# A change to a kernel

A Trainium2 kernel in Tile for eight cores. Each change is traced through the code before it is run; then its result is given, and at the end why.

## The inputs

From the reference program:

~~~python
kernel_name = 'mk_prb_d1_jaxref_r4_b1caac'
_drawn_inputs = setup_float32
def setup_float32(seed: int=0):
    np.random.seed(seed)
    _w = jnp.asarray
    def _L0_attn_setup():
        import jax, jax.numpy as jnp
        import numpy as np
        H = 16
        G = 16
        R = 4
        WIN = 64
        NEG = -1000000000.0
        key = jax.random.key(0)
        ks = jax.random.split(key, 9)
        dm, D = (256, 256 // H)
        s = 0.02
        return {'x': jax.random.normal(ks[0], (1, 512, dm), dtype=jnp.float32), 'Wq': jax.random.normal(ks[1], (dm, dm), dtype=jnp.float32) * s, 'Wk': jax.random.normal(ks[2], (dm, dm), dtype=jnp.float32) * s, 'Wv': jax.random.normal(ks[3], (dm, dm), dtype=jnp.float32) * s, 'Wo': jax.random.normal(ks[4], (dm, dm), dtype=jnp.float32) * s, 'Wck': jax.random.normal(ks[5], (G * D, D), dtype=jnp.float32) * s, 'Wcv': jax.random.normal(ks[6], (G * D, D), dtype=jnp.float32) * s, 'Wg': jax.random.normal(ks[7], (D, 3), dtype=jnp.float32) * s, 'bg': jnp.zeros((3,), dtype=jnp.float32)}
    _L0_attn_in = _L0_attn_setup()
    def _L0_ffn_setup():
        import jax, jax.numpy as jnp
        import numpy as np
        E = 8
        K = 2
        CAP_FACTOR = 1.0
        key = jax.random.key(0)
        k0, k1, k2, k3 = jax.random.split(key, 4)
        B, S, M, H = (4, 512, 256, 1024)
        x = jax.random.normal(k0, (B, S, M), jnp.float32)
        wg = jax.random.normal(k1, (M, E), jnp.float32) * 0.02
        w1 = jax.random.normal(k2, (E, M, H), jnp.float32) * 0.02
        b1 = jnp.zeros((E, H), jnp.float32)
        w2 = jax.random.normal(k3, (E, H, M), jnp.float32) * 0.02
        b2 = jnp.zeros((E, M), jnp.float32)
        return {'x': x, 'wg': wg, 'w1': w1, 'b1': b1, 'w2': w2, 'b2': b2}
    _L0_ffn_in = _L0_ffn_setup()
    _d = {'L0_attn_x': _L0_attn_in['x'], 'L0_attn_Wq': _L0_attn_in['Wq'], 'L0_attn_Wk': _L0_attn_in['Wk'], 'L0_attn_Wv': _L0_attn_in['Wv'], 'L0_attn_Wo': _L0_attn_in['Wo'], 'L0_attn_Wck': _L0_attn_in['Wck'], 'L0_attn_Wcv': _L0_attn_in['Wcv'], 'L0_attn_Wg': _L0_attn_in['Wg'], 'L0_attn_bg': _L0_attn_in['bg'], 'L0_ffn_wg': _L0_ffn_in['wg'], 'L0_ffn_w1': _L0_ffn_in['w1'], 'L0_ffn_b1': _L0_ffn_in['b1'], 'L0_ffn_w2': _L0_ffn_in['w2'], 'L0_ffn_b2': _L0_ffn_in['b2']}
    _x0 = _d['L0_attn_x']
    _d['L0_attn_x'] = jax.random.normal(jax.random.fold_in(jax.random.key(0), 1), (4, 2048, 256), dtype=_x0.dtype)
    del _x0
    return _d
def setup_float32(seed=0):
    import zlib
    import numpy as np
    out = dict(_drawn_inputs(seed))
    spreads = {'L0_attn_bg': (0.0, 0.8), 'L0_ffn_b1': (0.0, 0.8), 'L0_ffn_b2': (0.0, 0.53)}
    factors = {'L0_attn_Wq': 8.0,
     'L0_attn_Wk': 8.0,
     'L0_attn_Wv': 6.656,
     'L0_attn_Wo': 6.631,
     'L0_attn_Wck': 8.0,
     'L0_attn_Wcv': 8.0,
     'L0_attn_Wg': 8.0,
     'L0_ffn_w1': 3.087}
    for name, (base, spread) in spreads.items():
        noise = np.random.default_rng([zlib.crc32(name.encode()), seed]).standard_normal(out[name].shape)
        drawn = base * np.exp(spread * noise) if base else spread * noise
        out[name] = jnp.asarray(drawn.astype(out[name].dtype))
    for name, factor in factors.items():
        out[name] = (out[name] * factor).astype(out[name].dtype)
    return out
def setup_inputs():
    return {k: jnp.asarray(v).astype(jnp.bfloat16) for k, v in setup_float32(0).items()}
~~~

## The kernel

This version passes the check below. Parts that the changes do not touch are left out, as marked.

~~~python
import contextlib
import numpy as np
import ml_dtypes
import concourse.bass as bass
from concourse import mybir
from concourse.kernels.custom_comms import mesh as cc_mesh
F32 = mybir.dt.float32
BF = mybir.dt.bfloat16
U32 = mybir.dt.uint32
I32 = mybir.dt.int32
AF = mybir.ActivationFunctionType
OP = mybir.AluOpType
AX = mybir.AxisListType
T, DM, NH, G, NB = 2048, 256, 16, 16, 128
NT, NJ = 16, 4
NEG = -1.0e9
BIG = 1.0e9
NTOK, NTT = 1024, 8
NE, HID, NS = 8, 1024, 24
CAP = 2048.0
OVER = 300
WB = 2
VW = 288
CQ, CWG, CW3, CK, CV, NW = 0, 256, 264, 272, 528, 784
def input_shard_spec():
    return {"L0_attn_x": (("core_a", "core_b"), None, None)}
def _consts():
# ... lines 28 to 51 left out
    bf["iota"] = np.tile(np.arange(128)[None, :], (128, 1))
    bf["pidx"] = np.tile(p[:, None], (1, 24))
    bf["tidx"] = np.tile(np.repeat(np.arange(8), 2)[None, :], (128, 1))
    bf["m128"] = np.tile(128.0 * np.arange(24)[None, :], (128, 1))
    bf["lt8"] = np.tile((np.arange(8)[:, None] > np.arange(8)[None, :]).reshape(1, 64), (128, 1))
    bf["eye8"] = np.tile(np.eye(8).reshape(1, 64), (128, 1))
# ... lines 58 to 61 left out
    return bf
def _consts_h(hh):
    bf = {}
    p = np.arange(128)
    t = 128 * hh + p
    b = np.arange(16)
    bf["cdiag"] = np.where(t[:, None] < 16 * (b[None, :] + 1), NEG, 0.0)
# ... lines 69 to 71 left out
    bf["z0"] = (t >= 16)[:, None]
    bf["caus"] = np.where((p[:, None] > p[None, :]) & (hh == 0), -BIG, 0.0)
    bf["hv"] = np.full((128, 1), float(hh))
    q = np.arange(512)
    tq = 256 * (q // 128) + 128 * hh + q % 128
    cm0 = np.zeros((128, 512))
    cm1 = np.zeros((128, 512))
# ... lines 79 to 86 left out
def _pack(bf):
    offs, cols = {}, 0
    for k, a in bf.items():
        offs[k] = (cols, a.shape[1])
        cols += a.shape[1]
    blob = np.zeros((128, cols), dtype=ml_dtypes.bfloat16)
    for k, a in bf.items():
        blob[:, offs[k][0] : offs[k][0] + offs[k][1]] = np.asarray(a, dtype=np.float32).astype(ml_dtypes.bfloat16)
    return blob, offs, cols
def _order_weights():
    w = np.zeros((64, 8 * 8), dtype=ml_dtypes.bfloat16)
    for c in range(8):
        for m in range(8):
            key = (c // 2, 2 * m + c % 2)
            for r in range(8):
                for m2 in range(8):
                    w[r * 8 + m2, c * 8 + m] = (r // 2, 2 * m2 + r % 2) < key
    return w
def kernel(tc, ins, outs):
    nc = tc.nc
    V, S, PE, PO, SY = nc.vector, nc.scalar, nc.tensor, nc.gpsimd, nc.sync
# ... lines 108 to 115 left out
    with contextlib.ExitStack() as es:
        cp = es.enter_context(tc.sbuf_pool(name="const", bufs=1))
        wp = es.enter_context(tc.sbuf_pool(name="work", bufs=2))
# ... lines 119 to 122 left out
        dr = es.enter_context(tc.tile_pool(name="dram", bufs=1, space=bass.MemoryType.DRAM))
        sp = es.enter_context(tc.sbuf_pool(name="setup", bufs=1))
        pid = SY.partition_id()
        hh = pid % 2
        xo = cp.tile([128, NTT, DM], BF, name="xo")
        xv = x_d[0].rearrange("(m u p) d -> u p m d", u=2, p=128)
        xs = {}
        def load_x(j, eng):
            xs[j] = sp.tile([128, 4, DM], BF, name="xs", tag="xs", bufs=2)
            eng.dma_start(out=xs[j][:], in_=x_d[0, 512 * j : 512 * (j + 1), :].rearrange("(n p) d -> p n d", p=128))
        load_x(0, S)
        SY.dma_start(out=xo[:], in_=xv[bass.ds(hh, 1)].rearrange("u p m d -> p (u m) d"))
        wall = sp.tile([128, 2, NW], BF, name="wall", tag="a4", bufs=1)
        S.dma_start(out=wall[:, :, CK : CK + 256], in_=ins["L0_attn_Wk"][:, :].rearrange("(k p) c -> p k c", p=128))
        cb = cp.tile([128, ncol], BF, name="cb")
        PO.dma_start(out=cb[:], in_=blob_d[:, :])
        def C(k):
            o, n = offs[k]
            return cb[:, o : o + n]
        load_x(1, SY)
        S.dma_start(out=wall[:, :, CQ : CQ + 256], in_=ins["L0_attn_Wq"][:, :].rearrange("(k p) c -> p k c", p=128))
        SY.dma_start(out=wall[:, :, CV : CV + 256], in_=ins["L0_attn_Wv"][:, :].rearrange("(k p) c -> p k c", p=128))
        S.dma_start(out=wall[:, :, CWG : CWG + 8], in_=ins["L0_ffn_wg"][:, :].rearrange("(k p) c -> p k c", p=128))
        chb = cp.tile([128, nch], BF, name="chb")
        SY.dma_start(out=chb[:], in_=blobh_d[:, bass.ds(hh * nch, nch)])
        def CH(k):
            o, n = offh[k]
            return chb[:, o : o + n]
        wct = sp.tile([16, 2, 16, 16], BF, name="wct")
        for i, nm in enumerate(("L0_attn_Wck", "L0_attn_Wcv")):
            PO.dma_start(out=wct[:, i], in_=ins[nm][:, :].rearrange("(g d) c -> d g c", d=16))
        wgt = cp.tile([16, 3], BF, name="wgt")
        PO.dma_start(out=wgt[:], in_=ins["L0_attn_Wg"][:, :])
        bg = cp.tile([1, 3], BF, name="bg")
        PO.dma_start(out=bg[:], in_=ins["L0_attn_bg"][:].unsqueeze(0))
        wo = cp.tile([128, 2, 256], BF, name="wo")
        S.dma_start(out=wo[:], in_=ins["L0_attn_Wo"][:, :].rearrange("(k p) c -> p k c", p=128))
        b1s = cp.tile([8, HID], BF, name="b1s")
        b2s = cp.tile([8, DM], BF, name="b2s")
        PO.dma_start(out=b1s[:], in_=ins["L0_ffn_b1"][:, :])
        PO.dma_start(out=b2s[:], in_=ins["L0_ffn_b2"][:, :])
        oww = cp.tile([64, 8], BF, name="oww")
        SY.dma_start(out=oww[:], in_=ow_d[:, bass.ds(pid * 8, 8)])
        ident = C("ident")
        mbd = C("mbd")
        ka = cp.tile([128, 4, 128 + T], BF, name="ka")
        vA = cp.tile([128, NT + 1, VW], BF, name="vA")
        vcA = cp.tile([128, VW], BF, name="vcA")
        kcbd = cp.tile([128, 4, 4, NB], BF, name="kcbd")
        qtm = cp.tile([128, NTT, NH, 16], BF, name="qtm")
        lgt = cp.tile([128, NTT, 11], F32, name="lgt")
        gtb = cp.tile([128, 3, NTT], F32, name="gtb")
        cmb = [cp.tile([128, 4, 128], BF, name=f"cmb{u}") for u in range(2)]
        rmx = cp.tile([128, 8], F32, name="rmx")
        om = [cp.tile([128, 4, 256], BF, name=f"om{u}") for u in range(2)]
        z0f = cp.tile([128, 2], F32, name="z0f")
        epsc = cp.tile([128, 1], F32, name="epsc")
        V.memset(epsc[:], 1e-5)
        PO.memset(vA[:, 0, :], 0.0)
        PO.memset(vA[:, 1:, 272:VW], 0.0)
        PO.memset(vA[:, 1:, 0:272].rearrange("p a (h e) -> p a h e", e=17)[:, :, :, 16:17], 1.0)
        PO.memset(vcA[:], 0.0)
        PO.memset(vcA[:, 0:272].rearrange("p (h e) -> p h e", e=17)[:, :, 16:17], 1.0)
        PO.memset(ka[:, :, 0:128], 0.0)
        mv = sp.tile([128, NT, 2], F32, name="mv")
        rs = sp.tile([128, NT], F32, name="rs")
        rsb = sp.tile([128, 2, NT], BF, name="rsb")
        mvo = cp.tile([128, NTT, 2], F32, name="mvo")
        rso = cp.tile([128, NTT], F32, name="rso")
        xT = {}
        def stats(src, dst, i):
            st = wp.tile([128, 6], F32, name="st", tag="st", bufs=4)
            V.bn_stats(st[:], src)
            V.bn_aggr(dst[:, i, :], st[:])
        def transpose4(src, key, ev=None):
            dst = xT[key] = sp.tile([128, 2, 512], BF, name="xT", tag="xT", bufs=3)
            tp = ps_m.tile([128, 2, 512], BF, name="tp", tag="m")
            for i in range(4):
                for k in range(2):
                    PE.transpose(tp[:, k, 128 * i : 128 * i + 128], src[:, i, 128 * k : 128 * k + 128], ident)
            if ev is None:
                S.activation(dst[:], tp[:], AF.Copy)
            else:
                V.tensor_copy(dst[:], tp[:])
        def rstd(dst, src, sl):
            S.activation(dst[:, sl], src[:, sl, 1], AF.Sqrt, bias=epsc[:])
            V.reciprocal(dst[:, sl], dst[:, sl])
        def xstat(j):
            if j >= 2:
                load_x(j, SY)
            for i in range(4):
                stats(xs[j][:, i, :], mv, 4 * j + i)
            sl = slice(4 * j, 4 * j + 4)
            rstd(rs, mv, sl)
            V.tensor_copy(rsb[:, 0, sl], rs[:, sl])
            V.tensor_tensor(rsb[:, 1, sl], rs[:, sl], rsb[:, 0, sl], OP.subtract)
            dm = wp.tile([128, 2, 2], F32, name="dm", tag="dm", bufs=2)
            dr_ = wp.tile([128, 2], F32, name="dr_", tag="dr_", bufs=2)
            mvv = mv[:, sl, :].rearrange("p (m u) c -> p u m c", u=2)
            rsv = rs[:, sl].rearrange("p (m u) -> p u m", u=2)
            osl = slice(2 * j, 2 * j + 2)
            V.tensor_tensor(dr_[:], rsv[:, 1], rsv[:, 0], OP.subtract)
            V.scalar_tensor_tensor(rso[:, osl], dr_[:], z0f[:, 1:2], rsv[:, 0], OP.mult, OP.add)
            V.tensor_tensor(dm[:], mvv[:, 1], mvv[:, 0], OP.subtract)
            V.scalar_tensor_tensor(mvo[:, osl, :], dm[:], z0f[:, 1:2], mvv[:, 0], OP.mult, OP.add)
        V.tensor_copy(z0f[:, 0:1], CH("z0"))
        V.tensor_copy(z0f[:, 1:2], CH("hv"))
        whl = [sp.tile([128, 2, n], BF, name=f"whl{u}") for u, n in enumerate((NW, CV))]
        def centre(c0, n):
            pwm = ps_m.tile([128, 512], F32, name="pwm", tag="m")
            for k in range(2):
                PE.matmul(pwm[:, 0:n], C("mean"), wall[:, k, c0 : c0 + n], start=(k == 0), stop=(k == 1))
            wcen = sp.tile([128, 2, 512], F32, name="wcen", tag="kkB", bufs=1)
            V.tensor_tensor(wcen[:, :, 0:n], wall[:, :, c0 : c0 + n],
                            pwm[:, 0:n].unsqueeze(1).to_broadcast([128, 2, n]), OP.subtract)
            V.tensor_copy(whl[0][:, :, c0 : c0 + n], wcen[:, :, 0:n])
            nl = 256 if c0 == CK else n
            PO.tensor_tensor(whl[1][:, :, c0 : c0 + nl], wcen[:, :, 0:nl], whl[0][:, :, c0 : c0 + nl], OP.subtract)
# ... lines 241 to 245 left out
        wav = sp.tile([128, 2, 16], F32, name="wav")
        wavb = sp.tile([128, 2, 16], BF, name="wavb")
        wavT = sp.tile([16, 256], BF, name="wavT")
        V.tensor_reduce(wav[:], wall[:, :, CQ : CQ + 256].rearrange("p k (h d) -> p k d h", d=16), AX.X, OP.add)
        V.tensor_scalar(wavb[:], wav[:], 1.0 / 16.0, None, OP.mult)
        tpw = ps_m.tile([128, 1024], BF, name="tpw", tag="m")
# ... lines 252 to 254 left out
        pw3 = ps_m.tile([128, 512], F32, name="pw3", tag="m")
# ... lines 256 to 261 left out
        bdk = sp.tile([128, 16, 8, 16], BF, name="bdk")
        bdv = sp.tile([128, 16, 8, 16], BF, name="bdv", tag="a4", bufs=1)
        pwc = ps_m.tile([128, 2, 256], F32, name="pwc", tag="m")
        for i in range(2):
            PE.matmul(pwc[:, i, :], C("rep")[0:16, :], wct[:, i].rearrange("p g c -> p (g c)"), start=True, stop=True)
        wc8 = sp.tile([128, 2, 16, 16], BF, name="wc8")
        S.activation(wc8[:].rearrange("p i g c -> p i (g c)"), pwc[:], AF.Copy)
        mbf = sp.tile([128, 2, 8], F32, name="mbf")
# ... lines 270 to 276 left out
        zlf = cp.tile([128, 2], F32, name="zlf")
        V.tensor_copy(zlf[:], C("zlo"))
        kmx = cp.tile([8, NJ], F32, name="kmx")
        qmx = cp.tile([128, 2], F32, name="qmx")
        kq = cp.tile([128, 2, 2], BF, name="kq")
        V.memset(kq[:], 0.0)
        shift = cp.tile([128, 2], F32, name="shift")
        def qproj(m):
            pq = ps_m.tile([128, 512], F32, name="pq", tag="m")
            ops = [(u, k) for u in range(2) for k in range(2)]
            for ix, (u, k) in enumerate(ops):
                PE.matmul(pq[:, 0:267], xT[f"o{m // 4}"][:, k, 128 * (m % 4) : 128 * (m % 4) + 128], whl[u][:, k, 0:267],
                          start=(ix == 0), stop=(ix == 3))
            V.tensor_scalar(qtm[:, m].rearrange("p h d -> p (h d)"), pq[:, 0:256], rso[:, m : m + 1], None, OP.mult)
            V.tensor_scalar(lgt[:, m, :], pq[:, 256:267], rso[:, m : m + 1], None, OP.mult)
        def qbound(g, late_=False):
            sq = sp.tile([128, 4, NH, 16], BF, name="sqq", tag="s2", bufs=2)
            src = qtm[:, 4 * g : 4 * g + 4]
            if late_:
                PO.tensor_tensor(sq[:], src, src, OP.mult)
            else:
                S.activation(sq[:], src, AF.Square)
            q2 = sp.tile([128, 64], F32, name="q2n", tag="q2n", bufs=1)
            V.tensor_reduce(q2[:], sq[:].rearrange("p i h d -> p (i h) d"), AX.X, OP.add)
            V.tensor_reduce(qmx[:, g : g + 1], q2[:], AX.X, OP.max)
        def kshift(g):
            V.tensor_copy(kq[:, g, 0:1], qmx[:, g : g + 1])
            kmm = cp.tile([8, 1], F32, name=f"kmm{g}")
            V.tensor_reduce(kmm[:], kmx[:, 0 : 2 * g + 2], AX.X, OP.max)
            V.tensor_copy(kq[0:8, g, 1:2], kmm[:])
            tk = ps_m.tile([128, 1024], BF, name="tk", tag="m")
            for u in range(2):
                PE.transpose(tk[0:1, 128 * u : 128 * u + 128], kq[:, g, u : u + 1], ident)
            mm2 = cp.tile([1, 2], F32, name=f"mm2{g}")
            V.tensor_reduce(mm2[:], tk[0:1, 0:256].rearrange("p (a b) -> p a b", a=2), AX.X, OP.max)
            ms = cp.tile([1, 1], F32, name=f"ms{g}")
            V.tensor_tensor(ms[:], mm2[:, 0:1], mm2[:, 1:2], OP.add)
            V.tensor_scalar(ms[:], ms[:], 0.125 * 1.03, -70.0, OP.mult, OP.add)
            msb = cp.tile([1, 1], BF, name=f"msb{g}")
            V.tensor_scalar(msb[:], ms[:], 1.01, 0.0, OP.mult, OP.max)
            psh = ps_m.tile([128, 512], F32, name="psh", tag="m")
            PE.matmul(psh[:, 0:1], C("ones")[0:1, :], msb[:], start=True, stop=True)
            V.tensor_scalar(shift[:, g : g + 1], psh[:, 0:1], -1.0, None, OP.mult)
        kTt, klt, vTt = {}, {}, {}
        def kprep(j, late_):
            pr_ = ps_m.tile([128, 512], F32, name="prr", tag="m")
            for i in range(4):
                for u in range(2):
                    PE.matmul(pr_[:, 128 * i : 128 * i + 128],
                              rsb[:, u, 4 * j + i : 4 * j + i + 1].to_broadcast([128, 128]), ident,
                              start=(u == 0), stop=(u == 1))
            rb = sp.tile([128, 512], F32, name="rb", tag="rb", bufs=2)
            if late_:
                V.tensor_copy(rb[:], pr_[:])
            else:
                S.activation(rb[:], pr_[:], AF.Copy)
            yield 600, 0
            H = j // 2
            if j % 2 == 0:
                if H == 0:
                    kTt[H] = wp.tile([128, 2, 2, 1024], BF, name="kkA", tag="cq", bufs=1)
                else:
                    kTt[H] = sp.tile([128, 2, 2, 1024], BF, name="kkB", tag="kkB", bufs=1)
                vTt[H] = sp.tile([128, 2, 1024], BF, name=f"vT{H}", tag=f"vT{H}", bufs=1)
            js = slice(512 * (j % 2), 512 * (j % 2) + 512)
            kT, klo = kTt[H][:, 0, :, js], kTt[H][:, 1, :, js]
            for o in range(2):
                pm = ps_m.tile([128, 512], F32, name="pm", tag="m")
                for ix in range(4):
                    u, k = ix // 2, ix % 2
                    PE.matmul(pm[:], whl[u][:, k, CK + 128 * o : CK + 128 * o + 128], xT[j][:, k, :],
                              start=(ix == 0), stop=(ix == 3))
                kt32 = sp.tile([128, 512], F32, name="kt32", tag="kt", bufs=2)
                V.tensor_tensor(kt32[:], pm[:], rb[:], OP.mult)
                V.tensor_copy(kT[:, o, :], kt32[:])
                PO.tensor_tensor(klo[:, o, :], kt32[:], kT[:, o, :], OP.subtract)
                for h in range(8):
                    hd = 8 * o + h
                    SY.dma_start(
                        out=ka[32 * (hd % 4) : 32 * (hd % 4) + 16, hd // 4, 128 + 512 * j : 640 + 512 * j],
                        in_=kT[16 * h : 16 * h + 16, o, :])
                yield 1100, 1000
            sq = sp.tile([128, 2, 512], BF, name="sqk", tag="s2", bufs=2)
            if late_:
                PO.tensor_tensor(sq[:], kT, kT, OP.mult)
            else:
                S.activation(sq[:], kT, AF.Square)
            yield 0, 3500
            km2 = cp.tile([8, 2], F32, name=f"km2{j}")
            for o in range(2):
                nrm = ps_m.tile([128, 512], F32, name="nrm", tag="m")
                PE.matmul(nrm[0:8, :], mbd, sq[:, o], start=True, stop=True)
                V.tensor_reduce(km2[:, o : o + 1], nrm[0:8, :], AX.X, OP.max)
            V.tensor_reduce(kmx[:, j : j + 1], km2[:], AX.X, OP.max)
            yield 500, 1000
        def onehot(H):
            dst = ka[:, :, 128 + 1024 * H : 1152 + 1024 * H].rearrange("p q (a b) -> p q a b", b=256)
            src = C("epat").unsqueeze(1).unsqueeze(1).to_broadcast([128, 4, 4, 256])
            if H == 0:
                S.activation(dst, src, AF.Copy)
            else:
                V.tensor_copy(dst, src)
        def vprep(j, late_):
            vT = vTt[j // 2][:, :, 512 * (j % 2) : 512 * (j % 2) + 512]
            vtm = sp.tile([128, 4, 256], BF, name="vtm", tag="s2", bufs=2)
            for i2 in range(2):
                pm = ps_m.tile([128, 2, 256], F32, name="pmv", tag="m")
                for i in range(2):
                    tt = 4 * j + 2 * i2 + i
                    for k in range(2):
                        PE.matmul(pm[:, i, :], xT[j][:, k, 128 * (tt % 4) : 128 * (tt % 4) + 128],
                                  whl[0][:, k, CV : CV + 256], start=(k == 0), stop=(k == 1))
                t0 = 4 * j + 2 * i2
                V.tensor_tensor(vtm[:, 2 * i2 : 2 * i2 + 2], pm[:],
                                rs[:, t0 : t0 + 2].unsqueeze(2).to_broadcast([128, 2, 256]), OP.mult)
                PO.tensor_copy(vA[:, 1 + t0 : 3 + t0, 0:272].rearrange("p a (h e) -> p a h e", e=17)[:, :, :, 0:16],
                               vtm[:, 2 * i2 : 2 * i2 + 2].rearrange("p i (h d) -> p i h d", d=16))
                yield 550, 1500
            tp = ps_m.tile([128, 2, 512], BF, name="vtp", tag="m")
            for i in range(4):
                for o in range(2):
                    PE.transpose(tp[:, o, 128 * i : 128 * i + 128], vtm[:, i, 128 * o : 128 * o + 128], ident)
            if late_:
                V.tensor_copy(vT, tp[:])
            else:
                S.activation(vT, tp[:], AF.Copy)
            yield 550, 1500
        def compress(b0_, n, kT, klo, vT):
            bs = slice(b0_, b0_ + n)
            hi = sp.tile([128, 2, 2, n], BF, name="kchi", tag="kchi", bufs=1)
            lo = sp.tile([128, 2, 2, n], BF, name="kclo", tag="kclo", bufs=1)
            for q2_ in range(2):
                pk = [ps_m.tile([128, 512], F32, name="pk", tag="m") for _ in range(2)]
                for g in range(16):
                    for u, src in enumerate((kT, klo)):
                        for hf in range(2):
                            hs = slice(64 * hf, 64 * hf + 64)
                            PE.matmul(pk[hf][:, 0:n], bdk[hs, g].rearrange("p a b -> p (a b)"),
                                      src[hs, q2_, :].rearrange("p (n g) -> p g n", g=16)[:, g, :],
                                      start=(g + u == 0), stop=(g + u == 16), skip_group_check=True)
                for hf in range(2):
                    V.tensor_copy(hi[:, hf, q2_], pk[hf][:, 0:n])
                    V.tensor_tensor(lo[:, hf, q2_], pk[hf][:, 0:n], hi[:, hf, q2_], OP.subtract)
                yield 1100, 600
            V.tensor_scalar(lo[:], lo[:], zlf[:, 1:2], None, OP.mult)
            V.scalar_tensor_tensor(lo[:], hi[:], zlf[:, 0:1], lo[:], OP.mult, OP.add)
            for quad in range(4):
                V.tensor_tensor(kcbd[:, quad, :, bs], lo[:, quad % 2, quad // 2].unsqueeze(1).to_broadcast([128, 4, n]),
                                C("m4").unsqueeze(2).to_broadcast([128, 4, n]), OP.mult)
            pm = ps_m.tile([128, 512], F32, name="pmc", tag="m")
            for o in range(2):
                for g in range(16):
                    PE.matmul(pm[bs, 128 * o : 128 * o + 128],
                              vT[:, o, :].rearrange("p (n g) -> p g n", g=16)[:, g, :],
                              bdv[:, g].rearrange("p a b -> p (a b)"), start=(g == 0), stop=(g == 15))
                yield 1100, 300
            V.tensor_copy(vcA[bs, 0:272].rearrange("p (h e) -> p h e", e=17)[:, :, 0:16],
                          pm[bs, 0:256].rearrange("p (h d) -> p h d", d=16))
        def drain(gen):
            for _ in gen:
                pass
        def masks(g, quad, res):
            np_ = 4 * (g + 1)
            qsrc = qtm[:, 4 * g : 4 * g + 4, 4 * quad : 4 * quad + 4, :]
            qq = wp.tile([128, 4, 4, 32], BF, name="qq", tag="qq", bufs=1)
            for z in range(2):
                PO.tensor_copy(qq[:, :, :, 16 * z : 16 * z + 16], qsrc)
            q2 = wp.tile([128, 512], BF, name="q2", tag="q2", bufs=2)
            tp = ps_m.tile([128, 1024], BF, name="q2p", tag="m")
# ... lines 446 to 449 left out
            cq = wp.tile([128, 4, 8, 4, 32], BF, name="cq", tag="cq", bufs=1)
            for i in range(4):
                n = min(np_, 4 * g + i + 1)
                PO.tensor_copy(cq[:, i, 0:n, :, 0:16], qsrc[:, i].unsqueeze(1).to_broadcast([128, n, 4, 16]))
            cm = cmb[quad % 2]
            for i in range(4):
                m = 4 * g + i
                n = 16 * (m + 1)
                sc = ps_m.tile([128, 4, 128], F32, name="sc", tag="m")
                PE.matmul(sc[:, :, 0:n], q2[:, 128 * i : 128 * i + 128], kcbd[:, quad, :, 0:n],
                          start=True, stop=False, skip_group_check=True)
                PE.matmul(sc[:, :, n - 16 : n], ident, CH("cdiag").unsqueeze(1).to_broadcast([128, 4, 16]),
                          start=False, stop=True, skip_group_check=True)
                mx = wp.tile([128, 4, 8], F32, name="mx", tag="mx", bufs=3)
                for r in range(4):
                    V.max(mx[:, r, :], sc[:, r, 0:n])
                dst = cq[:, i, 0 : m + 1, :, 16:32]
                V.tensor_tensor(dst, sc[:, :, 0:n].rearrange("p r (a b) -> p a r b", b=16),
                                mx[:, :, 3:4].unsqueeze(1).to_broadcast([128, m + 1, 4, 16]), OP.is_lt)
                nd = cm[:, i].rearrange("p (r z) -> p r z", z=32)[:, :, 31]
                if m == 0:
                    fa = CH("fa").unsqueeze(1).to_broadcast([128, 4, 16])
                    fb = CH("fb").unsqueeze(1).to_broadcast([128, 4, 16])
                    V.tensor_tensor(cq[:, 0, 0, :, 16:32], cq[:, 0, 0, :, 16:32], fa, OP.mult)
                    V.tensor_tensor(cq[:, 0, 0, :, 16:32], cq[:, 0, 0, :, 16:32], fb, OP.add)
                    V.tensor_scalar(nd, mx[:, :, 0], -1.0, z0f[:, 0:1], OP.mult, OP.mult)
                else:
                    V.tensor_scalar(nd, mx[:, :, 0], -1.0, None, OP.mult)
                yield 350, (700 if i < 3 else 2000)
            cmt = wp.tile([128, 512], BF, name="cmt", tag="cmt", bufs=2)
            tp = ps_m.tile([128, 1024], BF, name="cmp", tag="m")
# ... lines 481 to 484 left out
            qa = wp.tile([128, 3328], BF, name="qa", tag="qa", bufs=2)
# ... lines 486 to 493 left out
            for a in range(0, len(todo), 8):
                ch = todo[a : a + 8]
                tp = ps_m.tile([128, 1024], BF, name="qap", tag="m")
                for ix, (c, i, P) in enumerate(ch):
                    PE.transpose(tp[:, 128 * ix : 128 * ix + 128], cq[:, i, P].rearrange("p a b -> p (a b)"), ident)
                V.tensor_copy(qa[:, ch[0][0] : ch[0][0] + 128 * len(ch)], tp[:, 0 : 128 * len(ch)])
                yield 70 * len(ch), 800
            res.append((q2, cmt, qa, pos))
        klt2 = {}
        def local_keys(g, quad):
            t = wp.tile([128, 1024], BF, name="kl", tag="kl", bufs=2)
            SY.dma_start(out=t[:], in_=ka[:, quad, bass.ds(hh * 128 + 1024 * g, 1024)])
            klt2[(g, quad)] = t
        vlt = {}
        def local_vals(g):
            t = wp.tile([128, 8, VW], BF, name="vl", tag="vl", bufs=1)
            SY.dma_start(out=t[:], in_=vA[:, bass.ds(hh + 8 * g, 8), :])
            vlt[g] = t
        def jobs(g, quad, ops):
# ... lines 513 to 516 left out
            sh = shift[:, g : g + 1]
            kl, vl = klt2[(g, quad)], vlt[g]
            J = []
            def get(key, pool, name, tag):
                if key not in st:
                    st[key] = pool.tile([128, 512], F32, name=name, tag=tag)
                return st[key]
            def comp(a):
                def sc():
                    t = st["c", a] = ps_s.tile([128, 2, 512], F32, name="sct", tag="s")
                    for w in range(3):
                        for a_ in range(2):
                            r = 2 * a + a_
                            rr = slice(32 * r, 32 * r + 32)
                            if w == 0:
                                l, rh = kcbd[rr, quad, r, 0:nb], q2[rr, :]
                            elif w == 1:
                                s0 = 96 - 64 * g
# ... lines 535 to 539 left out
                def ex():
                    p = st["pc", a] = pp.tile([128, 2, 512], BF, name="pc", tag="pt", bufs=4)
                    S.activation(p[0 : nb - 1], st["c", a][0 : nb - 1], AF.Exp, scale=0.25)
                def post():
                    if a == 0:
                        return
                    oc = ps_m.tile([128, 512], F32, name="oc", tag="m")
                    for r in range(4):
                        h = 4 * quad + r
                        PE.matmul(oc[32 * r : 32 * r + 32, :], vcA[0 : nb - 1, 17 * h : 17 * h + 32],
                                  st["pc", r // 2][0 : nb - 1, r % 2, :], start=True, stop=True, skip_group_check=True)
                    st["ob", 0] = wp.tile([128, 512], BF, name="osb", tag="osb", bufs=4)
                    V.tensor_copy(st["ob", 0][:], oc[:])
                return sc, ex, post, 2, 1000
            def halo(a):
                def sc():
                    t = st["h", a] = ps_s.tile([128, 2, 512], F32, name="slh", tag="s")
                    for i in range(4):
                        for a_ in range(2):
                            r = 2 * a + a_
                            PE.matmul(t[:, a_, 32 * i : 32 * i + 32], kl[32 * r : 32 * r + 16, 256 * i : 256 * i + 128],
                                      q2[32 * r : 32 * r + 16, 128 * i : 128 * i + 32], start=True, stop=True,
                                      skip_group_check=True)
                def ex():
                    if a == 0:
                        st["plh"] = pp.tile([128, 4, 128], BF, name="plh", tag="plh", bufs=1)
                    plh = st["plh"]
                    S.activation(plh[:, 2 * a : 2 * a + 2], st["h", a][:, :, 0:128], AF.Exp, scale=0.25, bias=sh)
                    if a == 1:
                        PO.tensor_tensor(plh[:].rearrange("p a (i c) -> p (a i) c", c=32),
                                         plh[:].rearrange("p a (i c) -> p (a i) c", c=32),
                                         lmask[:, 128:160].unsqueeze(1).to_broadcast([128, 16, 32]), OP.mult)
                return sc, ex, (lambda: None), 1, 250
            def own(a):
                def sc():
                    t = st["o", a] = ps_s.tile([128, 2, 512], F32, name="slo", tag="s")
                    for i in range(4):
                        for a_ in range(2):
                            r = 2 * a + a_
                            PE.matmul(t[:, a_, 128 * i : 128 * i + 128],
                                      kl[32 * r : 32 * r + 16, 256 * i + 128 : 256 * i + 256],
                                      q2[32 * r : 32 * r + 16, 128 * i : 128 * i + 128], start=True, stop=True,
                                      skip_group_check=True)
                def ex():
                    pl = st["pl", a] = pp.tile([128, 2, 512], BF, name="pl", tag="pl", bufs=2)
                    S.activation(pl[:], st["o", a][:], AF.Exp, scale=0.25, bias=sh)
                    (V if a else PO).tensor_tensor(pl[:].rearrange("p a (i c) -> p (a i) c", c=128),
                                     pl[:].rearrange("p a (i c) -> p (a i) c", c=128),
                                     lmask[:, 0:128].unsqueeze(1).to_broadcast([128, 8, 128]), OP.mult)
                def post():
                    if a == 0:
                        return
                    ol = ps_m.tile([128, 512], F32, name="ol", tag="m")
                    for i in range(4):
                        for r in range(4):
                            h = 4 * quad + r
                            PE.matmul(ol[32 * r : 32 * r + 32, 128 * i : 128 * i + 128],
                                      vl[:, 2 * i + 1, 17 * h : 17 * h + 32], st["pl", r // 2][:, r % 2, 128 * i : 128 * i + 128],
# ... lines 598 to 603 left out
                    st["ob", 2] = wp.tile([128, 512], BF, name="osb", tag="osb", bufs=4)
# ... lines 605 to 609 left out
            def sel(ui, a):
                u = units[ui]
                def sc():
                    ss = st["s", a] = ps_s.tile([128, 2, 512], F32, name="ss", tag="s")
                    for kt, c0 in u:
                        P = kt // 2
# ... lines 616 to 626 left out
                def ex():
                    pt = st["pt", ui, a] = pp.tile([128, 2, 512], BF, name="pt", tag="pt", bufs=4)
                    S.activation(pt[:], st["s", a][:], AF.Exp, scale=0.25, bias=sh)
                def post():
                    if a == 0:
                        return
                    if ui == 0:
                        st["os"] = ps_o.tile([128, 512], F32, name="os", tag="o")
                    os_ = st["os"]
                    for kt, c0 in u:
                        P = kt // 2
# ... lines 638 to 644 left out
                    if ui == len(units) - 1:
                        st["ob", 1] = wp.tile([128, 512], BF, name="osb", tag="osb", bufs=4)
# ... lines 647 to 653 left out
        def norm(g, quad, osb):
            yield 0, 1300
            tpa = ps_m.tile([128, 2, 4, 4, 32], BF, name="tpa", tag="m")
# ... lines 657 to 659 left out
            lz = wp.tile([128, 3, 4, 4], F32, name="lz", tag="lz", bufs=2)
            rc = wp.tile([128, 3, 4, 4], F32, name="rc", tag="rc", bufs=2)
            cf = wp.tile([128, 3, 4, 4], F32, name="cf", tag="cf", bufs=2)
            pr = wp.tile([128, 3, 16, 16], F32, name="pr", tag="pr", bufs=1)
            def half(tp, b0_, n):
                bsl = slice(b0_, b0_ + n)
                V.tensor_scalar(lz[:, bsl], tp[:, :, :, :, 16], 1e-35, None, OP.max)
                V.reciprocal(rc[:, bsl], lz[:, bsl])
                V.tensor_tensor(cf[:, bsl], rc[:, bsl],
                                gtb[:, bsl, 4 * g : 4 * g + 4].unsqueeze(3).to_broadcast([128, n, 4, 4]), OP.mult)
                V.tensor_tensor(pr[:, bsl].rearrange("p b i d -> p (b i) d"),
                                tp[:].rearrange("p b i r c -> p (b i r) c")[:, :, 0:16],
                                cf[:, bsl].rearrange("p b i r -> p (b i r)").unsqueeze(2).to_broadcast([128, 16 * n, 16]),
                                OP.mult)
            half(tpa, 0, 2)
            yield 600, 500
            tpb = ps_m.tile([128, 1, 4, 4, 32], BF, name="tpb", tag="m")
# ... lines 677 to 686 left out
        g2 = cp.tile([128, NTT, 2], F32, name="g2")
        slu = cp.tile([128, NTT, 2], U32, name="slu")
        tei = cp.tile([128, NS], I32, name="tei")
        ixu = cp.tile([128, NS], U32, name="ixu")
        pb1 = cp.tile([128, 8, NS], F32, name="pb1")
        ohe = cp.tile([8, 2, NS], BF, name="ohe")
        xnd = dr.tile([NTOK, DM], BF, name="xnd")
        yd = dr.tile([NS * 128, DM], BF, name="yd")
        cnt_d = dr.tile([8, 16], BF, name="cnt_d")
        cnta_d = dr.tile([64, 16], BF, name="cnta_d")
        def gates(g):
            bgp = ps_m.tile([128, 512], F32, name="bgp", tag="m")
            PE.matmul(bgp[:, 0:3], C("ones")[0:1, :], bg[:], start=True, stop=True)
            bgs = sp.tile([128, 3], F32, name="bgs", tag="bgs", bufs=1)
            V.tensor_copy(bgs[:], bgp[:, 0:3])
            gt = sp.tile([128, 4, 3], F32, name="gt", tag="gt", bufs=1)
            gm = sp.tile([128, 4], F32, name="gm", tag="gm", bufs=1)
            ms = slice(4 * g, 4 * g + 4)
            V.tensor_tensor(gt[:], lgt[:, ms, 8:11], bgs[:].unsqueeze(1).to_broadcast([128, 4, 3]), OP.add)
            V.tensor_reduce(gm[:], gt[:], AX.X, OP.max)
            V.tensor_tensor(gt[:], gt[:], gm[:].unsqueeze(2).to_broadcast([128, 4, 3]), OP.subtract)
            S.activation(gt[:], gt[:], AF.Exp)
            V.tensor_reduce(gm[:], gt[:], AX.X, OP.add)
            V.reciprocal(gm[:], gm[:])
            V.tensor_tensor(gtb[:, :, ms].rearrange("p b m -> p m b"), gt[:], gm[:].unsqueeze(2).to_broadcast([128, 4, 3]), OP.mult)
        rt = {}
        def routing():
            xno = sp.tile([128, NTT, DM], BF, name="xno", tag="vT0", bufs=1)
# ... lines 715 to 717 left out
            lm8 = sp.tile([128, NTT, 8], F32, name="lm8")
            li8 = sp.tile([128, NTT, 8], U32, name="li8")
# ... lines 720 to 722 left out
            lif = sp.tile([128, NTT, 2], F32, name="lif")
            V.tensor_copy(lif[:], li8[:, :, 0:2])
            mk = sp.tile([128, NTT, 2, 8], BF, name="mk")
            V.tensor_tensor(mk[:], lif[:].unsqueeze(3).to_broadcast([128, NTT, 2, 8]),
                            C("iota")[:, 0:8].unsqueeze(1).unsqueeze(1).to_broadcast([128, NTT, 2, 8]), OP.is_equal)
            gx = sp.tile([128, NTT], F32, name="gx")
            gd = sp.tile([128, NTT], F32, name="gd")
# ... lines 730 to 736 left out
            prk = ps_m.tile([128, 512], F32, name="prk", tag="m")
# ... lines 738 to 742 left out
            rk = sp.tile([128, 2, NTT, 2, 8], F32, name="rk")
            V.tensor_copy(rk[:].rearrange("p u a b c -> p (u a b c)"), prk[:, 0:256])
            ctm = sp.tile([128, NTT, 16], BF, name="ctm")
# ... lines 746 to 748 left out
            ct = sp.tile([128, 2, 8], F32, name="ct")
            V.tensor_reduce(ct[:].rearrange("p a b -> p (a b)"), prk[:, 256:384].rearrange("p (a c) -> p c a", c=16), AX.X, OP.add)
            ctt = sp.tile([128, 8], F32, name="ctt")
            V.tensor_tensor(ctt[:], ct[:, 0], ct[:, 1], OP.add)
            c88 = sp.tile([128, 8, 8], F32, name="c88")
            V.tensor_tensor(c88[:], ctt[:].unsqueeze(2).to_broadcast([128, 8, 8]),
                            C("m128")[:, 0:8].unsqueeze(1).to_broadcast([128, 8, 8]), OP.is_gt)
            ntl = sp.tile([128, 8], F32, name="ntl")
# ... lines 757 to 759 left out
            be = sp.tile([128, 2, 8], F32, name="be")
            V.tensor_reduce(be[:, 0], c88[:], AX.X, OP.add)
            V.tensor_tensor(be[:, 1], be[:, 0], ntl[:], OP.add)
            ofs = sp.tile([128, 2, 8], F32, name="ofs")
            V.tensor_scalar(ofs[:, 0], be[:, 0], 128.0, None, OP.mult)
            V.tensor_tensor(ofs[:, 1], ofs[:, 0], ct[:, 0], OP.add)
            tmk = sp.tile([128, NTT, 2, 8], F32, name="tmk")
            rt.update(rk=rk, tmk=tmk, mk=mk)
            slot = sp.tile([128, NTT, 2], F32, name="slot")
# ... lines 769 to 772 left out
            t24 = sp.tile([128, NS, 8], BF, name="t24")
            V.tensor_tensor(t24[:], C("iota")[:, 0:NS].unsqueeze(2).to_broadcast([128, NS, 8]),
                            be[:, 1].unsqueeze(1).to_broadcast([128, NS, 8]), OP.is_ge)
            tef = sp.tile([128, NS], F32, name="tef")
# ... lines 777 to 779 left out
            bed = sp.tile([8, 2, 8], F32, name="bed")
            V.tensor_tensor(bed[:], be[0:8], ident[0:8, 0:8].unsqueeze(1).to_broadcast([8, 2, 8]), OP.mult)
            bes = sp.tile([8, 2], F32, name="bes")
# ... lines 783 to 786 left out
            NK = NTT * 2
            slf = slot[:].rearrange("p a b -> p (a b)")
            sb_ = sp.tile([128, NK, NS], BF, name="sb_")
            V.tensor_tensor(sb_[:, :, 0 : NS - 1], slf.unsqueeze(2).to_broadcast([128, NK, NS - 1]),
                            C("m128")[:, 1:NS].unsqueeze(1).to_broadcast([128, NK, NS - 1]), OP.is_ge)
            sbi = sp.tile([128, NK], F32, name="sbi")
            V.tensor_reduce(sbi[:], sb_[:, :, 0 : NS - 1], AX.X, OP.add)
            sab = sp.tile([128, NK], BF, name="sab")
            V.scalar_tensor_tensor(sab[:], sbi[:], -128.0, slf, OP.mult, OP.add)
            pix = ps_m.tile([128, 2, NS], F32, name="pix", tag="m")
            ob = sp.tile([128, NK, 2, NS], BF, name="ob")
# ... lines 798 to 801 left out
            for i4 in range(0, NK, 4):
                oa = sp.tile([128, 4, 128], BF, name="oa", tag="oa", bufs=1)
# ... lines 804 to 809 left out
            ixf = sp.tile([128, 2, NS], F32, name="ixf")
            V.tensor_copy(ixf[:], pix[:])
            V.scalar_tensor_tensor(ixu[:], ixf[:, 1], 128.0, ixf[:, 0], OP.mult, OP.add)
        def capacity():
            rk, tmk, mk = rt["rk"], rt["tmk"], rt["mk"]
            cc_mesh.tile_mesh_allgather_device(tc, cnta_d[:], cnt_d[:], replica_groups=[list(range(8))])
            cnta = sp.tile([64, 16], BF, name="cnta")
            SY.dma_start(out=cnta[:], in_=cnta_d[:])
            yield 0, 16000
            gof = ps_m.tile([128, NTT, 2, 8], F32, name="gof", tag="m")
# ... lines 820 to 825 left out
            posn = sp.tile([128, NTT, 2], F32, name="posn")
# ... lines 827 to 830 left out
        def gather(t):
            xg = wp.tile([128, DM], BF, name="xg", tag="xg", bufs=2)
            PO.indirect_dma_start(xg[:], None, xnd[:], bass.IndirectOffsetOnAxis(ap=ixu[:, t : t + 1], axis=0))
            return xg
        def xgt(xg):
            tp = ps_m.tile([128, 1024], BF, name="xgt", tag="m")
            for k in range(2):
                PE.transpose(tp[:, 128 * k : 128 * k + 128], xg[:, 128 * k : 128 * k + 128], ident)
            xgT = wp.tile([128, 2, 128], BF, name="xgT", tag="xgT", bufs=2)
            V.tensor_copy(xgT[:].rearrange("p a b -> p (a b)"), tp[:, 0:256])
            return xgT
        def ffn_y(t, eo_, hs_, part):
            w1t, w2t = wts[t]
            if part == 0:
                py = pys[t] = ps_m.tile([128, 512], F32, name="py", tag="m")
# ... lines 846 to 851 left out
            ys = wp.tile([128, DM], BF, name="ys", tag="ys", bufs=2)
            V.tensor_copy(ys[:], py[:, 0:256])
            SY.dma_start(out=yd[128 * t : 128 * t + 128, :], in_=ys[:])
        pys = {}
        wts = {}
        def load_w(t):
            ev = SY.value_load(tei[0:1, t : t + 1], min_val=0, max_val=7)
            w1t = wp.tile([128, 2, HID], BF, name="w1t", tag="w1t", bufs=WB)
            w2t = wp.tile([128, 8, DM], BF, name="w2t", tag="w2t", bufs=WB)
            SY.dma_start(out=w1t[:], in_=ins["L0_ffn_w1"][bass.ds(ev, 1)].rearrange("e (k p) c -> p (e k) c", p=128))
            SY.dma_start(out=w2t[:], in_=ins["L0_ffn_w2"][bass.ds(ev, 1)].rearrange("e (k p) c -> p (e k) c", p=128))
            wts[t] = (w1t, w2t)
        def ffn_all():
# ... lines 865 to 870 left out
            for t in range(NS):
                w1t, w2t = wts[t]
                eo_ = None
                hs_ = wp.tile([128, 8, 128], BF, name="hs_", tag="hs_", bufs=2)
                for hf in range(2):
                    ph = ps_m.tile([128, 4, 128], F32, name="ph", tag="m")
                    hr = wp.tile([128, 4, 128], BF, name="hr", tag="hr", bufs=2)
# ... lines 878 to 899 left out
            for i in range(NTT):
                combine(i)
                yield 50, 1500
            yield from finish(0)
        def combine(i):
            xm = xo
            ygs = []
            for k in range(2):
                yg = wp.tile([128, DM], BF, name="yg", tag="yg", bufs=4)
                PO.indirect_dma_start(yg[:], None, yd[:], bass.IndirectOffsetOnAxis(ap=slu[:, i, k : k + 1], axis=0))
                ygs.append(yg)
            acc = wp.tile([128, DM], F32, name="acc", tag="acc", bufs=2)
            V.scalar_tensor_tensor(acc[:], ygs[0][:], g2[:, i, 0:1], xo[:, i, :], OP.mult, OP.add)
            V.scalar_tensor_tensor(xm[:, i, :], ygs[1][:], g2[:, i, 1:2], acc[:], OP.mult, OP.add)
        outv = out.rearrange("b (m u p) d -> p b u m d", u=2, p=128)
        def finish(g):
            tp = ps_m.tile([128, 2, 4, 128], BF, name="otp", tag="m")
            for k in range(2):
                for i in range(4):
                    PE.transpose(tp[:, k, i, :], om[g][:, i, 128 * k : 128 * k + 128], ident)
            ot = wp.tile([128, 2, 4, 128], BF, name="ot", tag="cq", bufs=1)
            V.tensor_copy(ot[:], tp[:])
            yield 600, 1500
            for i2 in range(2):
                pw = ps_m.tile([128, 2, 256], F32, name="pw", tag="m")
                for i in range(2):
                    for k in range(2):
                        PE.matmul(pw[:, i, :], ot[:, k, 2 * i2 + i, :], wo[:, k, :], start=(k == 0), stop=(k == 1))
                mine = wp.tile([128, 2, 256], BF, name="mine", tag="mine", bufs=2)
                m0 = 4 * g + 2 * i2
                yield 600, 1500
                V.tensor_tensor(mine[:], pw[:], xo[:, m0 : m0 + 2, :], OP.add)
                every = wp.tile([128, 8, 512], BF, name="every", tag="cq", bufs=1)
                cc_mesh.tile_mesh_allgather_device(tc, every[:], mine[:].rearrange("p a b -> p (a b)"),
                                                   "R P F -> S P R F", replica_groups=[list(range(8))])
                for r in range(8):
                    (SY if r % 2 else S).dma_start(
                        out=outv[:, r // 2, r % 2, m0 : m0 + 2, :],
                        in_=every[:, r, :].rearrange("p (m d) -> p m d", d=256))
        onehot(0)
        drain(kprep(0, False))
        drain(kprep(1, False))
        for m in range(4):
            qproj(m)
        first = []
        m00 = masks(0, 0, first)
        next(m00)
        drain(vprep(0, False))
        drain(vprep(1, False))
        drain(compress(0, 64, kTt[0][:, 0], kTt[0][:, 1], vTt[0][:]))
        drain(m00)
        qbound(0)
        kshift(0)
        gates(0)
        local_vals(0)
        local_keys(0, 0)
        xstat(2)
        xstat(3)
        onehot(1)
        transpose4(xs[2], 2)
        drain(kprep(2, False))
        transpose4(xs[3], 3)
        drain(kprep(3, False))
        drain(vprep(2, False))
        drain(vprep(3, False))
        drain(compress(64, 64, kTt[1][:, 0], kTt[1][:, 1], vTt[1][:]))
        transpose4(xo[:, 4:8], "o1")
        for m in range(4, 8):
            qproj(m)
        qbound(1, True)
        gates(1)
        kshift(1)
        drain(routing())
        clk = {"pe": 0.0, "act": [0.0, 0.0]}
        class Stream:
            def __init__(self, gen):
                self.gen, self.ok, self.done = gen, 0.0, False
            def step(self):
                try:
                    cost, lat = next(self.gen)
                except StopIteration:
                    self.done = True
                    return
                clk["pe"] += cost
                self.ok = clk["pe"] + lat
        streams = []
        def add(gen, front=False):
            st = Stream(gen)
            st.ok = clk["pe"]
            streams.insert(0, st) if front else streams.append(st)
            return st
        def fill(until):
            while clk["pe"] < until:
                live = [t for t in streams if not t.done and t.ok <= clk["pe"]]
                if not live:
                    break
                live[0].step()
            streams[:] = [t for t in streams if not t.done]
        def finish_stream(t):
            while not t.done:
                clk["pe"] = max(clk["pe"], t.ok)
                t.step()
        def bg_moe():
            pb = ps_m.tile([128, 8, NS], F32, name="pb", tag="m")
            for hc in range(8):
                PE.matmul(pb[:, hc, :], b1s[:, 128 * hc : 128 * hc + 128], ohe[:, 0, :], start=True, stop=True)
            V.tensor_copy(pb1[:], pb[:])
            yield 500, 500
            add(capacity(), True)
            yield from ffn_all()
# ... lines 1010 to 1012 left out
        def flush(k):
            while pend and pend[0][0] <= k:
                pend.pop(0)[1]()
# ... lines 1016 to 1018 left out
        with tc.manual_schedule(engines={mybir.EngineType.PE, mybir.EngineType.Activation}):
            for ix, (g, q) in enumerate(seq):
# ... lines 1021 to 1031 left out
                J = jobs(g, q, res[0])
# ... lines 1033 to 1044 left out
            while streams:
                clk["pe"] += 500
                fill(clk["pe"] + 10**4)
            drain(finish(1))
~~~

## The check

Each version is built for the chip and then run in the instruction-level simulator with its race detector on. The run must end, and the outputs must be finite and agree with the reference within bounds. A version can fail by a data race, a semaphore race, a deadlock, NaN or inf, wrong values, a read of memory that it has not written, or a refusal by the build. The simulator fills memory that was never written with NaN and refuses most reads of bytes that still belong to an earlier tile. Tile gives a tile its slot at its first write; tiles of one tag take their slots in the order in which the code first writes them, while other ready work may be reordered; a deadlock over slots is found when the kernel is built.

## Change 1, to the kernel above

~~~diff
--- before.py
+++ after.py
@@ -124,6 +124,7 @@
         sp = es.enter_context(tc.sbuf_pool(name="setup", bufs=1))
         pid = SY.partition_id()
         hh = pid % 2
+        hp_ = PO.partition_id() % 2
         xo = cp.tile([128, NTT, DM], BF, name="xo")
         xv = x_d[0].rearrange("(m u p) d -> u p m d", u=2, p=128)
         xs = {}
@@ -502,12 +503,12 @@
         klt2 = {}
         def local_keys(g, quad):
             t = wp.tile([128, 1024], BF, name="kl", tag="kl", bufs=2)
-            SY.dma_start(out=t[:], in_=ka[:, quad, bass.ds(hh * 128 + 1024 * g, 1024)])
+            PO.dma_start(out=t[:], in_=ka[:, quad, bass.ds(hp_ * 128 + 1024 * g, 1024)])
             klt2[(g, quad)] = t
         vlt = {}
         def local_vals(g):
             t = wp.tile([128, 8, VW], BF, name="vl", tag="vl", bufs=1)
-            SY.dma_start(out=t[:], in_=vA[:, bass.ds(hh + 8 * g, 8), :])
+            PO.dma_start(out=t[:], in_=vA[:, bass.ds(hp_ + 8 * g, 8), :])
             vlt[g] = t
         def jobs(g, quad, ops):
             q2, cmt, qa, pos = ops
@@ -899,7 +900,7 @@
                 yield 650, 0
             for i in range(NTT):
                 combine(i)
-                yield 50, 1500
+                yield 0, 2500
             yield from finish(0)
         def combine(i):
             xm = xo
@@ -917,7 +918,7 @@
             for k in range(2):
                 for i in range(4):
                     PE.transpose(tp[:, k, i, :], om[g][:, i, 128 * k : 128 * k + 128], ident)
-            ot = wp.tile([128, 2, 4, 128], BF, name="ot", tag="cq", bufs=1)
+            ot = sp.tile([128, 2, 4, 128], BF, name="ot", tag="vT1", bufs=1)
             V.tensor_copy(ot[:], tp[:])
             yield 600, 1500
             for i2 in range(2):
@@ -929,7 +930,7 @@
                 m0 = 4 * g + 2 * i2
                 yield 600, 1500
                 V.tensor_tensor(mine[:], pw[:], xo[:, m0 : m0 + 2, :], OP.add)
-                every = wp.tile([128, 8, 512], BF, name="every", tag="cq", bufs=1)
+                every = sp.tile([128, 8, 512], BF, name="every", tag="kkB", bufs=1)
                 cc_mesh.tile_mesh_allgather_device(tc, every[:], mine[:].rearrange("p a b -> p (a b)"),
                                                    "R P F -> S P R F", replica_groups=[list(range(8))])
                 for r in range(8):
@@ -953,9 +954,15 @@
         gates(0)
         local_vals(0)
         local_keys(0, 0)
+        transpose4(xo[:, 4:8], "o1")
+        for m in range(4, 8):
+            qproj(m)
         xstat(2)
         xstat(3)
+        drain(routing())
         onehot(1)
+        qbound(1, True)
+        gates(1)
         transpose4(xs[2], 2)
         drain(kprep(2, False))
         transpose4(xs[3], 3)
@@ -963,13 +970,7 @@
         drain(vprep(2, False))
         drain(vprep(3, False))
         drain(compress(64, 64, kTt[1][:, 0], kTt[1][:, 1], vTt[1][:]))
-        transpose4(xo[:, 4:8], "o1")
-        for m in range(4, 8):
-            qproj(m)
-        qbound(1, True)
-        gates(1)
         kshift(1)
-        drain(routing())
         clk = {"pe": 0.0, "act": [0.0, 0.0]}
         class Stream:
             def __init__(self, gen):
~~~

### Trace

1. Hunks in order.
 - `hp_ = PO.partition_id() % 2`: a new GpSimd-side value, used by the next hunk.
 - `local_keys`, `local_vals`: the loads into tags `kl` (bufs=2) and `vl` (bufs=1) go from the SY queue to the PO queue, offset by `hp_`.
 - `ffn_all`: `yield 50, 1500` becomes `yield 0, 2500`.
 - `finish`: `ot` moves from `wp` tag `cq` to `sp` tag `vT1`; `every` moves from `wp` tag `cq` to `sp` tag `kkB`.
 - Main order: `transpose4(xo[:, 4:8], "o1")` and `qproj(4..7)` go before `xstat(2)`, `xstat(3)`; `routing()`, `qbound(1, True)` and `gates(1)` go before `kprep(2)`.

2. Queue change. Does `hp_` give the same parity as `hh`? Both are a partition id modulo 2 on the same core. For g=0 the `ka` slice is columns `hp_*128` to `hp_*128+1023`; for g=1 it ends at most at 128+1024+1024 = 2176 = 128+T, the tile's width. The `vA` slice for g=1 ends at row 1+8+8 = 17 = NT+1. Both stay in bounds. The source bytes come from SY DMAs, PO copies and memsets, and Tile puts a semaphore wait on each of those dependencies, so the new queue loses no wait. The transfers are plain SBUF copies without a transpose, which the Trainium skill allows from GpSimd.

3. Yield costs. `yield 0, 2500` alters only `clk["pe"]` and `ok`, which pick the trace order of streams. With zero cost, can `fill` spin? Each `combine` sets `ok` 2500 later than the present clock, so that stream stops being live and the loop breaks or serves another; the final loop adds to the clock before each `fill`. It ends.

4. Slots in `finish`. `vT1` holds `[128, 2, 1024]` BF = 4096 B; `ot` is 2·4·128·2 = 2048 B and fits. `kkB` holds 2·2·1024·2 = 8192 B; `every` is 8·512·2 = 8192 B and fits. Is the former owner still read? `kTt[1]` and `vTt[1]` are last read in printed code by `compress(64, 64, ...)`, drained before the scheduled part. No reader is left waiting on the new tiles.

5. Transposes. Tag `xT` has 3 slots. The new order of first writes is `o1`, `2`, `3`. `xT["o1"]` is read by `qproj(4..7)`, `xT[2]` and `xT[3]` by `kprep` and `vprep`. Three live tiles fit three slots, and the earlier tiles `0`, `1`, `o0` have their printed readers before this point. `xo[:, 4:8]` was loaded at the start. The source of the transpose is present.

6. `qproj(4)` in its new place. It ends with `V.tensor_scalar(qtm[:, m]..., pq[:, 0:256], rso[:, m : m + 1], None, OP.mult)` and the same scalar for `lgt[:, m, :]`. So m=4 reads `rso[:, 4:5]`, m=5 column 5, m=6 column 6, m=7 column 7. Who wrote those columns by then?

7. The printed writer of `rso` is in `xstat(j)`: `osl = slice(2 * j, 2 * j + 2)` and `V.scalar_tensor_tensor(rso[:, osl], dr_[:], z0f[:, 1:2], rsv[:, 0], OP.mult, OP.add)`. By hand: j=0 writes columns 0:2, j=1 writes 2:4, j=2 writes 4:6, j=3 writes 6:8. `rso` is created by `cp.tile([128, NTT], F32, name="rso")` and no printed memset touches it. Before the change `xstat(2)` and `xstat(3)` were issued ahead of `qproj(4)`; after it they follow `qproj(7)`.

8. Could Tile reorder the write ahead of the read? Dependencies follow the access history in code order: a read of columns 4:8 coded first, then a write, is a write-after-read, so the write waits for the read. Could the left-out set-up lines fill columns 4:8? The first-half calls of `xstat` are not printed; the printed calls for j=2 and j=3 are the ones that cover columns 4:8, and they stand after the reads. The suspicion holds on every schedule.

9. Consequence. `rso` sits in the `const` pool with one buffer, so its columns 4:8 are fresh bytes filled with NaN. If the read went through, `qtm[:, 4:8]` and `lgt[:, 4:8, :]` would inherit them; `gates(1)` and `routing()` would consume those logits, and `ixu` and `slu` would rest on them. Later, `xstat(2)` fills `rso` correctly, but `qtm` and `lgt` are not recomputed.

10. The remaining moves. `routing()` follows both `xstat` calls, so any use there of `mvo` or `rso` finds written columns; its body is partly left out. `xno` takes tag `vT0` after `compress(0, 64, ...)` has drained. `qbound(1, True)` still precedes `kshift(1)`, so `qmx[:, 1:2]` is written before its read. `kmx` columns 0:4 are written by all four `kprep` calls before `kshift(1)`. No second fault here.

11. Weighing. The queue, slots and scheduling edits close. The read of `rso[:, 4:8]` ahead of its only printed writers is certain and comes early. The forecast is failure at a read of memory never written, with NaN on the way as the nearest alternative label.

Verdict before the run: it reads memory that it has not written, or goes out of bounds (chance of passing: 3 in 100).

### Result

The version read memory that it had not written, or went out of bounds.

~~~text
concourse.bass_interp.WorkerFailure: Worker process crashed during simulation: 1 (exit code 1), 2 (exit code 1), 3 (exit code 1), 4 (exit code 1), 5 (exit code 1), 6 (exit code 1), 7 (exit code 1), 8 (exit code 1)
Worker 1 raised RuntimeError: Attempt to read data for sbuf tensor rso_176 (id: 37) accessed memory that's uninitialized
(The other workers' errors are in this exception's `raised`, and on stderr.)
~~~

## Trying a fix

Steps 6 and 7 found it: the tensor `rso_176` of the message is `rso`, whose columns 4:8 `qproj(4)` to `qproj(7)` read before `xstat(2)` and `xstat(3)` write them. The repair must put both writers before that loop; only the order of these calls is at fault.

~~~diff
--- before.py
+++ after.py
@@ -956,8 +956,8 @@
         local_keys(0, 0)
         transpose4(xo[:, 4:8], "o1")
+        xstat(2)
+        xstat(3)
         for m in range(4, 8):
             qproj(m)
-        xstat(2)
-        xstat(3)
         drain(routing())
         onehot(1)
~~~

`xstat(2)` fills `rso` columns 4:6 and `xstat(3)` columns 6:8 before the loop reads them, and `lgt` is complete before `routing()`. No tile or byte is added, and the order of first writes in tag `xT` stays. The remaining risk is a fault the first one hid: the PO loads, the tiles moved to `vT1` and `kkB`, or a left-out line of `routing()` that needs something coded later. These looked sound in print. Chance of passing: 85 in 100.

The patched version passed the check.

The run confirms that both `xstat` calls ahead of the loop clear the message and that no second fault showed (the patched version was not run on a chip). The patch cures the fault. It keeps every hunk of the change and gives up only the place of `qproj(4)` to `qproj(7)` ahead of the two `xstat` calls. The queue, slot and yield hunks passed together; no run tested one alone.

## Why change 1 failed

The rule that decides the case, that unwritten memory may as a rule not be read, comes from the check and its message. Tile takes dependencies from the access history in code order, so it could not turn the later write into one that the read waits for. Before the change the same `qproj` lines were protected because both `xstat` calls stood earlier.

By the code a chip would be harmed too (not run): it would scale the queries, gate logits and routing logits of tiles 4 to 7 by whatever bytes lay there, and nothing printed recomputes `qtm` or `lgt` afterwards.

The trace in hindsight. The forecast was right. Steps 6 to 8 decided it. The first-half `xstat` calls are not printed, as step 8 admits; the message names `rso` but no columns, and together with the pass once both printed writers stand ahead of the loop it settles that doubt. Step 4 rested partly on unprinted code: the left-out lines of `norm`, `routing` and the job helpers were not checked for the tags `vT1` and `kkB`, but the patched version keeps those slot moves and passes. It also keeps the queue change and the zero-cost yield of steps 2 and 3. Two statements are incomplete, neither of which touches the verdict. Step 2 lists the source bytes as SY DMAs, PO copies and memsets, but `onehot` also writes `ka` with `S.activation` and `V.tensor_copy`; Tile tracks those writes too. Step 9 says that `xstat(2)` later fills `rso`, but it writes only columns 4 and 5, and `xstat(3)` writes 6 and 7.

To carry over. When a call is moved earlier in a Tile kernel, list every column it reads, per-token scale factors included, and find the call that writes each one; a writer left behind in code order becomes a later write that waits for the read, not a write that the read waits for.
